# A change to a kernel

A Trainium2 kernel in raw Bass. Each change is traced through the code before it is run; then its result is given, and at the end why.

## The inputs

From the reference program:

~~~python
kernel_name = 'mk_vit_tower_postln_d4_tok_img768_r4_bf567a'
~~~

The reference program's inputs, by name, type and shape:

~~~text
x: float32 [16, 3, 96, 96]
L0_tok_W: float32 [192, 768]
L0_tok_b: float32 [192]
L0_tok_cls_tok: float32 [1, 1, 192]
L0_tok_pos_emb: float32 [1, 37, 192]
L0_attn_W_attn: float32 [192, 576]
L0_attn_b_attn: float32 [576]
L0_attn_W_proj: float32 [192, 192]
L0_attn_b_proj: float32 [192]
L0_ffn_slot_params: float32 [192, 8, 4]
L0_ffn_scale: float32 []
L0_ffn_W_down: float32 [8, 192, 24]
L0_ffn_b_down: float32 [8, 24]
L0_ffn_W_up: float32 [8, 24, 192]
L0_ffn_b_up: float32 [8, 192]
L1_attn_Wq: float32 [192, 192]
L1_attn_bq: float32 [192]
L1_attn_Wk: float32 [192, 192]
L1_attn_bk: float32 [192]
L1_attn_Wv: float32 [192, 192]
L1_attn_bv: float32 [192]
L1_attn_Wp: float32 [192, 192]
L1_attn_bp: float32 [192]
L1_ffn_Wr: float32 [192, 8]
L1_ffn_w1: float32 [8, 192, 768]
L1_ffn_w3: float32 [8, 192, 768]
L1_ffn_w2: float32 [8, 768, 192]
L1_ffn_s1: float32 [192, 768]
L1_ffn_s3: float32 [192, 768]
L1_ffn_s2: float32 [768, 192]
L2_attn_qkv_w: float32 [576, 192]
L2_attn_qkv_b: float32 [576]
L2_attn_out_w: float32 [192, 192]
L2_attn_out_b: float32 [192]
L2_attn_rel_pos_emb: float32 [33, 16]
L2_ffn_Wr: float32 [192, 8]
L2_ffn_br: float32 [8]
L2_ffn_Wgu: float32 [8, 192, 384]
L2_ffn_bgu: float32 [8, 384]
L2_ffn_Wd: float32 [8, 192, 192]
L2_ffn_bd: float32 [8, 192]
L3_attn_w_qkv: float32 [576, 192]
L3_ffn_gate_w: float32 [16, 192]
L3_ffn_w1: float32 [16, 512, 192]
L3_ffn_w2: float32 [16, 192, 512]
L3_ffn_w3: float32 [16, 512, 192]
L3_ffn_sw1: float32 [1024, 192]
L3_ffn_sw2: float32 [192, 1024]
L3_ffn_sw3: float32 [1024, 192]
~~~

## The kernel

This version passes the check below. Parts that the changes do not touch are left out, as marked.

~~~python
from contextlib import ExitStack
import numpy as np
import concourse.bass as bass
from concourse import mybir
F32 = mybir.dt.float32
BF16 = mybir.dt.bfloat16
F16 = mybir.dt.float16
ACT = mybir.ActivationFunctionType
ALU = mybir.AluOpType
AX = mybir.AxisListType
B, T, D, H = 16, 37, 192, 12
HD = D // H
# ... lines 13 to 16 left out
HALF = N // 2
# ... lines 18 to 21 left out
BANK = 512
SPLIT = 256.0
# ... lines 24 to 33 left out
FFN = {1: (6, 8, 6, 128, 1), 2: (0, 8, 2, 96, 2), 3: (8, 16, 4, 128, 1)}
# ... lines 35 to 117 left out
def to_feature_major(nc, src, dst, ident, tag):
    with ExitStack() as ctx:
        sb, ps, sem = alloc(nc, ctx)
        tp = ps(tag + "_tp", [C, 4, BANK])
        ready = sem(tag + "_tp_ready")
        copied = sem(tag + "_tp_copied")
        with nc.Block() as block:
            @block.tensor
            def _(pe):
                for half in range(2):
                    turn_half(pe, src, tp, half, ident, ready)
            @block.scalar
            def _(act):
                for half in range(2):
                    keep_half(act, tp, dst, half, ready, copied)
def turn_half(pe, src, tp, half, ident, ready):
    for c in range(2):
# ... lines 135 to 137 left out
        mm.then_inc(ready, 1)
def keep_half(act, tp, dst, half, ready, copied):
    for c in range(2):
        act.wait_ge(ready, 2 * half + c + 1)
# ... lines 142 to 154 left out
    for half in range(2):
# ... lines 156 to 167 left out
    for half in range(2):
# ... lines 169 to 203 left out
def norm_to_feature_major(nc, h, dst, const, tag, split=None):
    ident = const["ident"]
    with ExitStack() as ctx:
# ... lines 207 to 209 left out
        ready = sem(tag + "_tp_ready")
# ... lines 211 to 220 left out
        with nc.Block() as block:
            @block.tensor
            def _(pe):
                for half in range(2):
                    pe.wait_ge(n.normalised, (half + 1) * (NP // 2))
                    turn_half(pe, h, tp, half, ident, ready)
# ... lines 227 to 237 left out
            def _(act):
                for half in range(2):
# ... lines 240 to 246 left out
                    keep_half(act, tp, dst, half, ready, copied)
# ... lines 248 to 268 left out
def attention(nc, I, layer, h, hT, const, held):
# ... lines 270 to 273 left out
    with ExitStack() as ctx:
# ... lines 275 to 293 left out
        def stage_x(act, j, k):
            for c in range(2):
                act.activation(x_stage[:, k, c, :, :, :],
                               hT[:, c, bass.ds(j * PT, PT)].rearrange("p (b t) -> p b t", b=2)
                               .unsqueeze(2).to_broadcast([C, 2, GH, T]), ACT.Copy).then_inc(x_staged, 1)
        with ExitStack() as pre:
# ... lines 300 to 302 left out
            taken = psem(p + "_product_taken")
# ... lines 304 to 307 left out
            with nc.Block() as block:
# ... lines 309 to 322 left out
                def _(pe):
# ... lines 324 to 327 left out
                    for s in range(4):
                        co, half = s // 2, s % 2
                        for m, name in enumerate(kinds):
# ... lines 331 to 333 left out
                            elif n > 8:
                                pe.wait_ge(taken, n - 8)
# ... lines 336 to 340 left out
                    if rel:
                        pe.wait_ge(taken, 4 * KN)
# ... lines 343 to 351 left out
                def _(act):
                    for j in range(2):
                        stage_x(act, j, j)
                    if not rope:
                        for s in range(4):
                            co, half = s // 2, s % 2
                            for m, name in enumerate(kinds):
# ... lines 359 to 361 left out
                                act.activation(dst[:, co, half * HALF:(half + 1) * HALF],
                                               acc[0:C, n % 8, 0:HALF], ACT.Identity,
                                               bias=bias[:, co, m:m + 1]).then_inc(taken, 1)
# ... lines 365 to 373 left out
                def _(dve):
                    dve.wait_ge(product, 1)
                    dve.tensor_tensor(bp[:, :], bp[:, :], acc[0:PT, 0, 0:D], ALU.add).then_inc(bias_taken, 1)
                    if rope:
                        for s in range(4):
                            co, half = s // 2, s % 2
                            for m in range(2):
                                dst = (qT, kT)[m]
                                for t in range(2):
# ... lines 383 to 386 left out
                                    dve.scalar_tensor_tensor(out, src, bias[:, co, 2 * m + t:2 * m + t + 1],
                                                             table[:, t, :].unsqueeze(1).to_broadcast([C, B // 2, T]),
                                                             ALU.add, ALU.mult).then_inc(taken, 1)
                                dve.wait_ge(taken, s * KN + 2 * m + 2)
                                dve.tensor_tensor(dst[:, co, half * HALF:(half + 1) * HALF], straight[:, m, :],
                                                  turned[:, m, :], ALU.add)
        with ExitStack() as main:
# ... lines 394 to 428 left out
            def stage_k(engine, j, k, done):
                for c in range(2):
                    engine.tensor_tensor(k_blocks[:, k, c, :, :, :],
                                         kT[:, c, bass.ds(j * PT, PT)].rearrange("p (b t) -> p b t", b=2)
# ... lines 433 to 435 left out
            with nc.Block() as block:
                @block.sync
                def _(sp):
# ... lines 439 to 441 left out
                    if rel:
                        for i in range(4):
                            sp.wait_ge(grid_stored[i], 32)
                        def rel_pair(i, k, later):
                            if later:
                                sp.wait_ge(scores, 2 * i + k - 1)
                            for img in range(2):
                                src = bass.AP(grid_dram.tensor, (2 * i + k) * (PT * H * SHIFTS) + img * T * H * SHIFTS + T - 1,
# ... lines 450 to 466 left out
                def _(pe):
# ... lines 468 to 478 left out
                    def score(i, k, later):
# ... lines 480 to 483 left out
                        elif k == 0:
# ... lines 485 to 503 left out
                    def body(i, later, more):
                        for k in range(2):
# ... lines 506 to 516 left out
                            if more:
# ... lines 518 to 529 left out
                            if more and later:
# ... lines 531 to 545 left out
                def _(act):
                    def stage_q(j, k):
                        act.activation(q_stage[:, k, :, :], qT[:, :, bass.ds(j * PT, PT)], ACT.Copy).then_inc(q_staged, 1)
# ... lines 549 to 586 left out
                def _(dve):
# ... lines 588 to 606 left out
                    def add(t, k):
                        dve.wait_ge(y_ready, t + 1)
                        hj = h[:, bass.ds(t, 1), :].rearrange("p a d -> p (a d)")
                        dve.tensor_tensor(hj, hj, y_of(k), ALU.add).then_inc(added, 1)
                    def body(i, later, more):
                        for k in range(2):
# ... lines 613 to 621 left out
                            if more or k == 0:
# ... lines 623 to 636 left out
def soft_mixture(nc, h, unit, unitT, const, held):
    ident = const["ident"]
    with ExitStack() as ctx:
        sb, ps, sem = alloc(nc, ctx)
        slots, scale, down, bdown, up, bup, own_expert, own_image, own_image4 = (
            held["sm_" + n] for n in ("slots", "scale", "down", "bdown", "up", "bup", "own_expert", "own_image", "own_image4"))
# ... lines 643 to 684 left out
        with nc.Block() as block:
# ... lines 686 to 691 left out
            def _(pe):
# ... lines 693 to 726 left out
                for q in range(4):
                    for e in range(2):
                        mm = pe.matmul(t_ps[:, q // 2, (q % 2) * D:(q % 2 + 1) * D], lhsT=masked[:, e, q * 128:(q + 1) * 128],
                                       rhs=up[:, e, :], start=(e == 0), stop=(e == 1))
# ... lines 731 to 824 left out
def router(nc, layer, hT, comb, comb_dram, const, held):
    shared, E, upe, M, per_body = FFN[layer]
# ... lines 827 to 924 left out
def capacity(nc, comb, comb_dram, rows, held):
    E = FFN[1][1]
    PER = 3 * NP - 1
    with ExitStack() as ctx:
        sb, ps, sem = alloc(nc, ctx)
        before = sb("cap_before", [PT, 2, NP, N], BF16)
# ... lines 931 to 939 left out
        with nc.Block() as block:
            @block.sync
            def _(sp):
                def body(i, again):
                    for k in range(2):
                        if again:
                            sp.wait_ge(loaded[k], 16 * i)
                        src = bass.AP(comb_dram.tensor, (2 * i + k) * N, [[0, 128], [1, N]])
                        sp.dma_start(rows[:, bass.ds(1 + 2 * i + k, 1), :].rearrange("p a n -> p (a n)"),
# ... lines 949 to 957 left out
            def _(dve):
                def mask(e, k):
                    row = rows[:, bass.ds(1 + e, 1), :].rearrange("p a n -> p (a n)")
# ... lines 961 to 965 left out
                def body(i, again):
                    for k in range(2):
                        e = 2 * i + k
                        row = rows[0:PT, bass.ds(1 + e, 1), :].rearrange("p a n -> p (a n)")
                        dve.wait_ge(loaded[k], 16 * i + 16)
                        if again:
                            dve.wait_ge(ranked, e - 1)
                        for j in range(NP):
                            own = comb[:, j, bass.ds(e, 1)]
# ... lines 975 to 980 left out
                        if again or k == 1:
# ... lines 982 to 987 left out
            def _(pe):
                pe.wait_ge(ones_ready, 1)
                def body(i, again):
                    for k in range(2):
                        e = 2 * i + k
                        if again:
# ... lines 994 to 1009 left out
def experts(nc, I, layer, h, split, weights_dram, const, rows=None):
    shared, E, upe, M, per_body = FFN[layer]
    p = f"ffn{layer}"
    ring = upe * per_body
    units = shared + E * upe
    bodies = units // ring
    plain = shared // upe
    S = 2 * ring
    rest = D - 128
    WG, WR, WD = 0, 2 * M, 4 * M
    WEND = WD + D
    ALPHA, LIMIT = 1.702, 7.0
    GU = SPLIT * SPLIT
# ... lines 1023 to 1025 left out
    with ExitStack() as ctx:
        sb, ps, sem = alloc(nc, ctx)
        w = sb(p + "_w", [128, ring, WEND])
        w_high = sb(p + "_w_high", [128, ring, WEND], F16)
        w_low = sb(p + "_w_low", [128, ring, WEND], F16)
# ... lines 1031 to 1033 left out
        silu = sb(p + "_silu", [M, 2, HALF])
        up = sb(p + "_up", [M, 2, HALF])
        inner = sb(p + "_inner", [M, 4, HALF])
        high = sb(p + "_inner_high", [M, 4, HALF], F16)
        low = sb(p + "_inner_low", [M, 4, HALF], F16)
        yT = sb(p + "_yT", [C, 2, N])
        gu_ps = ps(p + "_gu_ps", [128, 4, BANK])
        y_ps = ps(p + "_y_ps", [128, 4, BANK])
        loaded = [sem(f"{p}_unit_loaded{k}") for k in range(ring)]
# ... lines 1043 to 1046 left out
        gu = sem(p + "_gate_up_ready")
        taken = sem(p + "_gate_up_taken")
        silued = sem(p + "_silu_ready")
        product = sem(p + "_product_ready")
        ready = sem(p + "_inner_ready")
# ... lines 1052 to 1057 left out
        if clamped:
            gate = sb(p + "_gate", [M, 2, HALF])
            ubias = sb(p + "_ubias", [M, E * upe, 2])
# ... lines 1061 to 1065 left out
            gated = sem(p + "_gate_clamped")
            upped = sem(p + "_up_clamped")
        with nc.Block() as block:
            @block.sync
            def _(sp):
                def load(i, k):
                    sp.dma_start(w[:, k, :], I[p + "_w"][bass.ds(i * ring + k, 1), :, :].rearrange("a p m -> p (a m)")
# ... lines 1073 to 1075 left out
                if clamped:
                    sp.dma_start(ubias[:, :, :], I[p + "_ubias"]).then_inc(small, 16)
                    sp.dma_start(dbias[:, :], I[p + "_dbias"]).then_inc(small, 16)
                    sp.dma_start(combT[:, :], weights_dram).then_inc(small, 16)
                    sp.dma_start(rows[:, 0:per_body, :].rearrange("p e n -> p (e n)"),
                                 bass.AP(weights_dram.tensor, 0, [[0, 128], [1, per_body * N]])).then_inc(first_rows_loaded, 16)
                for k in range(2, ring):
                    load(0, k)
                if clamped:
                    sp.dma_start(rows[:, per_body:, :].rearrange("p e n -> p (e n)"),
                                 bass.AP(weights_dram.tensor, per_body * N, [[0, 128], [1, (E - per_body) * N]])
                                 ).then_inc(rows_loaded, 16)
                elif not given:
                    sp.dma_start(rows[:, plain:, :].rearrange("p e n -> p (e n)"),
                                 bass.AP(weights_dram.tensor, 0, [[0, 128], [1, E * N]])).then_inc(rows_loaded, 16)
                with sp.Fori(1, bodies) as i:
                    for k in range(ring):
                        sp.wait_ge(w_low_ready, (i - 1) * ring + k + 1)
                        load(i, k)
            @block.gpsimd
            def _(pool):
                if plain and not given:
                    pool.memset(rows[:, 0:plain, :], 1.0).then_inc(rows_set, 1)
                if clamped:
                    pool.wait_ge(small, 48)
                    pool.tensor_scalar(ubias[:, :, :], ubias[:, :, :], GU, None, ALU.mult).then_inc(scaled, 1)
                    pool.tensor_scalar(dbias[:, :], dbias[:, :], SPLIT, None, ALU.mult).then_inc(scaled, 1)
                def keep_low(i, n):
                    pool.wait_ge(high_ready, i * S + n + 1)
                    pool.tensor_tensor(low[:, n % 4, :], inner[:, n % 4, :], high[:, n % 4, :],
                                       ALU.subtract).then_inc(low_ready, 1)
                with pool.Fori(0, bodies) as i:
                    for n in range(S):
                        keep_low(i, n)
            @block.tensor
            def _(pe):
                def gate_up(i, n):
                    k, half = n // 2, n % 2
                    cols = slice(half * HALF, (half + 1) * HALF)
                    for m in range(2):
                        out = gu_ps[0:M, 2 * half + m, 0:HALF]
                        first, second = slice(WG + m * M, WG + (m + 1) * M), slice(WR + m * M, WR + (m + 1) * M)
# ... lines 1118 to 1122 left out
                    mm.then_inc(gu, 1)
                def down(i, n, start=False, stop=False):
                    k, half = n // 2, n % 2
                    pe.wait_ge(low_ready, i * S + n + 1)
                    for c in range(2):
                        out = y_ps[0:C, 2 * half + c, 0:HALF]
                        cols = slice(WD + c * C, WD + (c + 1) * C)
                        pe.matmul(out, lhsT=w_high[0:M, k, cols], rhs=high[:, n % 4, :], start=start, stop=False, skip_group_check=True)
                        pe.matmul(out, lhsT=w_high[0:M, k, cols], rhs=low[:, n % 4, :], start=False, stop=False, skip_group_check=True)
                        mm = pe.matmul(out, lhsT=w_low[0:M, k, cols], rhs=high[:, n % 4, :], start=False, stop=stop, skip_group_check=True)
                    mm.then_inc(downed, 1)
                def body(i, again):
                    for n in range(S):
                        if n % 2 == 0:
                            pe.wait_ge(w_low_ready, i * ring + n // 2 + 1)
                        if again or n >= 2:
                            pe.wait_ge(taken, i * S + n - 1)
                        gate_up(i, n)
                        if n >= lag:
                            down(i, n - lag, start=not again and not clamped and n < lag + 2)
                        elif again:
                            down(i - 1, S + n - lag)
                if clamped:
                    pe.wait_ge(scaled, 2)
                    for half in range(2):
                        for c in range(2):
                            pe.matmul(y_ps[0:C, 2 * half + c, 0:HALF], lhsT=dbias[:, c * C:(c + 1) * C],
                                      rhs=combT[:, half * HALF:(half + 1) * HALF], start=True, stop=False,
                                      skip_group_check=True)
                body(0, False)
                with pe.Fori(1, bodies) as i:
                    body(i, True)
                for n in range(S - lag, S):
                    down(bodies - 1, n, stop=n >= S - 2)
                for j in range(NP):
                    if j % 4 == 0:
                        pe.wait_ge(kept, 2 * (j // 4) + 2)
                    for c in range(2):
                        mm = pe.transpose(gu_ps[0:PT, j // 2, (j % 2) * D + c * C:(j % 2) * D + (c + 1) * C],
                                          yT[:, c, j * PT:(j + 1) * PT], ident[0:C, 0:C])
                    mm.then_inc(turned, 1)
            @block.scalar
            def _(act):
                def split_unit(i, k, again):
                    act.wait_ge(loaded[k], 16 * i + 16)
                    if again:
                        act.wait_ge(downed, (i - 1) * S + 2 * k + 2)
                    act.activation(w_high[:, k, :], w[:, k, :], ACT.Copy, scale=SPLIT).then_inc(w_high_ready, 1)
                def keep_high(i, n, again):
                    act.wait_ge(ready, i * S + n + 1)
                    if again or n >= 4:
                        act.wait_ge(downed, i * S + n - 3)
                    act.activation(high[:, n % 4, :], inner[:, n % 4, :], ACT.Copy).then_inc(high_ready, 1)
                def body(i, again, more):
                    for n in range(S):
                        k, half = n // 2, n % 2
                        s = i * S + n
                        if clamped:
                            act.wait_ge(gated, s + 1)
                            act.activation(silu[:, half, :], gate[:, half, :], ACT.Silu, scale=ALPHA / GU).then_inc(silued, 1)
                        else:
                            act.wait_ge(gu, s + 1)
                            act.activation(silu[:, half, :], gu_ps[0:M, 2 * half, 0:HALF], ACT.Silu,
                                           scale=1.0 / GU).then_inc(silued, 1)
                        if n:
                            keep_high(i, n - 1, again)
                        elif again:
                            keep_high(i - 1, S - 1, True)
                        if half == 0:
                            if k + 2 < ring:
                                split_unit(i, k + 2, again)
                            elif more:
                                split_unit(i + 1, k + 2 - ring, True)
                for k in range(2):
                    split_unit(0, k, False)
                body(0, False, True)
                with act.Fori(1, bodies - 1) as i:
                    body(i, True, True)
                body(bodies - 1, True, False)
                keep_high(bodies - 1, S - 1, True)
                act.wait_ge(downed, bodies * S)
                for half in range(2):
                    for c in range(2):
                        act.activation(yT[:, c, half * HALF:(half + 1) * HALF], y_ps[0:C, 2 * half + c, 0:HALF],
                                       ACT.Copy, scale=1.0 / SPLIT).then_inc(kept, 1)
            @block.vector
            def _(dve):
                def split_unit(i, k, again):
# ... lines 1211 to 1230 stand in the diff
                            dve.wait_ge(upped, s + 1)
                            dve.scalar_tensor_tensor(up[:, half, :], silu[:, half, :], 1.0 / (ALPHA * GU), up[:, half, :],
# ... lines 1233 to 1238 stand in the diff
                            dve.wait_ge(taken, s + 1)
                        row = rows[0:M, bass.ds(i * per_body + k // upe, 1), cols].rearrange("p a n -> p (a n)")
                        if again or n >= 4:
                            dve.wait_ge(low_ready, s - 3)
                        dve.tensor_tensor(inner[:, n % 4, :], up[:, half, :], row, ALU.mult).then_inc(ready, 1)
                        if half == 0:
                            if k + 2 < ring:
                                split_unit(i, k + 2, again)
                            elif more:
                                split_unit(i + 1, k + 2 - ring, True)
                for k in range(2):
                    split_unit(0, k, False)
                if plain and not given:
                    dve.wait_ge(rows_set, 1)
# ... lines 1253 to 1258 stand in the diff
                    dve.wait_ge(rows_loaded, 16)
                with dve.Fori(1, bodies - 1) as i:
                    body(i, True, True)
                body(bodies - 1, True, False)
                for q in range(NP // 2):
                    dve.wait_ge(turned, 2 * q + 2)
                    dve.tensor_tensor(h[:, 2 * q:2 * q + 2, :], h[:, 2 * q:2 * q + 2, :],
                                      gu_ps[0:PT, q, 0:2 * D].rearrange("p (a d) -> p a d", a=2), ALU.add).then_inc(added, 1)
def ternary_attention(nc, h, hT, const, held):
    identb = const["identb"]
    with ExitStack() as ctx:
        sb, ps, sem = alloc(nc, ctx)
        W3 = 3 * D
        qT = sb("ta_qT", [C, 2, N], BF16)
        kT = sb("ta_kT", [C, 2, N], BF16)
        tern = sb("ta_tern", [PT, NP, W3], BF16)
        means = sb("ta_means", [128, 3])
        limit = sb("ta_limit", [128, 1])
        out_scale = sb("ta_out_scale", [128, 1])
        ones = const["ones"]
        with ExitStack() as pre:
            psb, pps, psem = alloc(nc, pre)
            w = held["ta_w"]
            wt = psb("ta_wt", [C, 2, W3])
            below = psb("ta_w_below", [C, 2, W3])
            wsum = psb("ta_wsum", [C, 1])
            ws = psb("ta_ws", [128, 1])
            wlim = psb("ta_wlim", [128, 2])
            qkv = psb("ta_qkv", [PT, NP, W3])
            lower = psb("ta_lower", [PT, NP, D], BF16)
            norm1 = psb("ta_norm1", [PT, NP, 3 * H])
            sums = psb("ta_sums", [PT, NP, 3])
            lims = psb("ta_lims", [128, 2, 3])
            acc = pps("ta_acc", [128, 4, BANK])
            stat = pps("ta_stat", [128, BANK])
            trans = pps("ta_trans", [128, 2, 2 * BANK], BF16)
            step = psem("ta_weight_step")
            wsummed = psem("ta_weight_sum_ready")
            projected = psem("ta_projected")
            copied = psem("ta_projection_copied")
            normed = psem("ta_norm_step")
            summed = psem("ta_sums_ready")
            mstep = psem("ta_mean_step")
            tready = psem("ta_ternary_ready")
            turned = psem("ta_transposed")
            tcopied = psem("ta_transposed_copied")
            with nc.Block() as block:
                @block.tensor
                def _(pe):
                    pe.wait_ge(step, 1)
                    pe.matmul(stat[:, 0:1], lhsT=ones[0:C, :], rhs=wsum[:, :], start=True, stop=True).then_inc(wsummed, 1)
                    pe.wait_ge(step, 5)
                    for j in range(NP):
                        if j >= 2:
                            pe.wait_ge(copied, 2 * (j - 1))
                        for part in range(2):
                            for c in range(2):
                                mm = pe.matmul(acc[0:PT, 2 * (j % 2) + part, 0:W3 // 2], lhsT=hT[:, c, j * PT:(j + 1) * PT],
                                               rhs=wt[:, c, part * (W3 // 2):(part + 1) * (W3 // 2)],
                                               start=(c == 0), stop=(c == 1))
                            mm.then_inc(projected, 1)
                    pe.wait_ge(summed, NP)
                    pe.matmul(stat[:, 0:3 * NP], lhsT=ones[0:PT, :], rhs=sums[:, :, :].rearrange("p j a -> p (j a)"),
                              start=True, stop=True).then_inc(wsummed, 1)
                    for a in range(2):
                        pe.wait_ge(tready, a + 1)
                        for c in range(2):
                            if a:
                                pe.wait_ge(tcopied, c + 1)
                            for j in range(NP):
                                mm = pe.transpose(trans[0:C, c, j * PT:(j + 1) * PT],
                                                  tern[:, j, a * D + c * C:a * D + (c + 1) * C], identb[0:PT, 0:PT])
                            mm.then_inc(turned, 1)
                @block.scalar
                def _(act):
                    act.wait_ge(step, 5)
                    for j in range(NP):
                        for part in range(2):
                            act.wait_ge(projected, 2 * j + part + 1)
                            act.activation(qkv[:, j, part * (W3 // 2):(part + 1) * (W3 // 2)],
# ... lines 1339 to 1388 left out
        with ExitStack() as main:
# ... lines 1390 to 1412 left out
            with nc.Block() as block:
                @block.gpsimd
                def _(pool):
                    def body(i, later):
                        for k in range(2):
# ... lines 1418 to 1420 left out
                            pool.tensor_copy(q_stage[:, k, :, :], qT[:, :, bass.ds(j * PT, PT)]).then_inc(staged, 1)
                            for c in range(2):
                                pool.tensor_tensor(k_blocks[:, k, c, :, :, :],
                                                   kT[:, c, bass.ds(j * PT, PT)].rearrange("p (b t) -> p b t", b=2)
# ... lines 1425 to 1452 left out
                def _(dve):
                    dve.memset(s_ps[:, :, :], 0.0).then_inc(cleared, 1)
                    def body(i):
                        for k in range(2):
                            j = 2 * i + k
                            dve.wait_ge(scores, j + 1)
                            dve.tensor_reduce(dsum[:, bass.ds(j, 1)], s_ps[0:SR, k, 0:H * T], AX.X, ALU.add,
                                              apply_absolute_value=True)
                            dve.tensor_copy(dots[:, bass.ds(j, 1), :].rearrange("p a n -> p (a n)"),
# ... lines 1462 to 1494 left out
            with nc.Block() as block:
                @block.tensor
                def _(pe):
                    def value(i, k, later):
# ... lines 1499 to 1501 left out
                        for img in range(2):
                            mm = pe.matmul(v_ps[0:GK, k, img * D:(img + 1) * D], lhsT=const["copy_keys"][:, img, :],
                                           rhs=tern[:, bass.ds(j, 1), 2 * D:3 * D].rearrange("p a d -> p (a d)"),
                                           start=True, stop=True)
                        mm.then_inc(values, 1)
                    def body(i, later, more):
                        for k in range(2):
# ... lines 1509 to 1516 left out
                            if more:
# ... lines 1518 to 1560 left out
                def _(dve):
                    def round_scores(n, k, later):
                        dn = dots[:, bass.ds(n, 1), :].rearrange("p a n -> p (a n)")
# ... lines 1564 to 1579 left out
                    def add(t, k):
                        dve.wait_ge(y_ready, t + 1)
                        hj = h[:, bass.ds(t, 1), :].rearrange("p a d -> p (a d)")
                        dve.scalar_tensor_tensor(hj, y_of(k), out_scale[0:PT, 0:1], hj,
                                                 ALU.mult, ALU.add).then_inc(added, 1)
                    def body(i, later, more):
                        for k in range(2):
                            t = 2 * i + k
                            if more or k == 0:
# ... lines 1589 to 1599 left out
def tower(nc, I, out, last=8):
# ... lines 1601 to 1608 left out
                 "half": sb("half", [C, 2, SP]), "own_head": sb("own_head", [C, HC]),
# ... lines 1610 to 1703 left out
def layouts(x):
# ... lines 1705 to 1742 left out
    def units(gate, up, down, M):
        e, inner = gate.shape[0], gate.shape[2]
        n = inner // M
        gu = np.stack([gate.reshape(e, D, n, M), up.reshape(e, D, n, M)], 3).transpose(0, 2, 1, 3, 4).reshape(e * n, D, 2 * M)
        dn = np.zeros((e * n, 128, D), np.float32)
        dn[:, :M] = down.reshape(e * n, M, D)
        return np.concatenate([gu[:, :128], np.concatenate([gu[:, 128:]] * 2, 1), dn], 2)
# ... lines 1750 to 1753 left out
    gu = x["L2_ffn_Wgu"]
    I2 = gu.shape[2] // 2
    ffn(2, [(gu[:, :, :I2], gu[:, :, I2:], x["L2_ffn_Wd"])])
# ... lines 1757 to 1765 left out
def kernel(**inputs):
# ... lines 1767 to 1771 left out
    I = {n[3:]: nc.dram_tensor(n, a.shape, F32, kind="ExternalInput").ap() for n, a in arrays.items()}
    I["rel_scratch"] = nc.dram_tensor("rel_scratch", (N, H * SHIFTS), F32, kind="Internal").ap()
    for layer in (1, 2, 3):
        I[f"comb_scratch{layer}"] = nc.dram_tensor(f"comb_scratch{layer}", (FFN[layer][1], N), F32, kind="Internal").ap()
# ... lines 1776 to 1779 left out
~~~

## The check

Each version is built for the chip and then run in the instruction-level simulator with its race detector on. The run must end, and the outputs must be finite and agree with the reference within bounds. A version can fail by a data race, a semaphore race, a deadlock, NaN or inf, wrong values, a read of memory that it has not written, or a refusal by the build. The simulator fills memory that was never written with NaN and refuses most reads of bytes that still belong to an earlier tile.

## Change 1, to the kernel above

~~~diff
--- before.py
+++ after.py
@@ -1211,20 +1211,28 @@
                     dve.wait_ge(w_high_ready, i * ring + k + 1)
                     dve.scalar_tensor_tensor(w_low[:, k, :], w[:, k, :], SPLIT, w_high[:, k, :],
                                              ALU.mult, ALU.subtract).then_inc(w_low_ready, 1)
+                def take(i, n, again):
+                    k, half = n // 2, n % 2
+                    s = i * S + n
+                    u = bass.ds(i * ring + k, 1)
+                    dve.wait_ge(gu, s + 1)
+                    if again or n >= 2:
+                        dve.wait_ge(silued, s - 1)
+                        dve.wait_ge(ready, s - 1)
+                    dve.tensor_scalar(gate[:, half, :], gu_ps[0:M, 2 * half, 0:HALF], ubias[:, u, 0], LIMIT * GU,
+                                      ALU.add, ALU.min).then_inc(gated, 1)
+                    dve.tensor_scalar(up[:, half, :], gu_ps[0:M, 2 * half + 1, 0:HALF], ubias[:, u, 1], LIMIT * GU,
+                                      ALU.add, ALU.min).then_inc(taken, 1)
                 def body(i, again, more):
                     for n in range(S):
                         k, half = n // 2, n % 2
                         s = i * S + n
                         cols = slice(half * HALF, (half + 1) * HALF)
-                        dve.wait_ge(gu, s + 1)
                         if clamped:
-                            u = bass.ds(i * ring + k, 1)
-                            if again or n >= 2:
-                                dve.wait_ge(silued, s - 1)
-                            dve.tensor_scalar(gate[:, half, :], gu_ps[0:M, 2 * half, 0:HALF], ubias[:, u, 0], LIMIT * GU,
-                                              ALU.add, ALU.min).then_inc(gated, 1)
-                            dve.tensor_scalar(up[:, half, :], gu_ps[0:M, 2 * half + 1, 0:HALF], ubias[:, u, 1], LIMIT * GU,
-                                              ALU.add, ALU.min).then_inc(taken, 1)
+                            if n + 1 < S:
+                                take(i, n + 1, again)
+                            elif more:
+                                take(i + 1, 0, True)
                             dve.wait_ge(taken, s + 1)
                             dve.tensor_scalar(up[:, half, :], up[:, half, :], -LIMIT * GU, GU, ALU.max, ALU.add).then_inc(upped, 1)
                             dve.wait_ge(silued, s + 1)
@@ -1233,6 +1241,7 @@
                                                      ALU.mult, ALU.mult).then_inc(product, 1)
                             dve.wait_ge(product, s + 1)
                         else:
+                            dve.wait_ge(gu, s + 1)
                             dve.wait_ge(silued, s + 1)
                             dve.scalar_tensor_tensor(up[:, half, :], gu_ps[0:M, 2 * half + 1, 0:HALF], 1.0 / GU, silu[:, half, :],
                                                      ALU.mult, ALU.mult).then_inc(taken, 1)
@@ -1253,6 +1262,7 @@
                 if clamped:
                     dve.wait_ge(scaled, 2)
                 if clamped:
+                    take(0, 0, False)
                     dve.wait_ge(first_rows_loaded, 16)
                 body(0, False, True)
                 if not given:
~~~

### Trace

1. The diff, hunk by hunk.
 - Hunk 1 adds `take(i, n, again)`. It waits on `gu`, `silued` and now `ready`, reads `gu_ps` banks 2·half and 2·half+1 and `ubias`, writes `gate[:, half]` and `up[:, half]`, and increments `gated` and `taken`. In the clamped branch, `body` now issues the take of the next step before finishing step n.
 - Hunk 2 puts `dve.wait_ge(gu, s + 1)` into the unclamped branch.
 - Hunk 3 issues `take(0, 0, False)` after the `scaled` wait and before `first_rows_loaded`.

2. Shapes. The definition of `clamped` is left out. `ubias` is `[M, E * upe, 2]` and is indexed by `i * ring + k`, which covers all units only when `shared` is 0. That is FFN[2] = (0, 8, 2, 96, 2): M=96, ring=4, units=16, bodies=4, S=8, 32 steps in all. `lag` is also left out; `elif again: down(i - 1, S + n - lag)` has a purpose only if it is at least 1.

3. Count of takes. The prologue issues take 0. `body(0, False, True)` issues 1..7 and then `take(1, 0, True)`, which is step 8. For i=1 and 2 the loop issues steps i·8+1 to i·8+8. The last body has `more` False: n=0..6 issue 25..31 and n=7 issues none. The total is 32, each once, so `gated` and `taken` end at 32 as before. The largest prefetched unit is (2+1)·4 = 12 from the loop and 15 in the last body, inside 16. `u` remains a one-wide `bass.ds`, so the scalar operand is still [96, 1].

4. Is `ubias` ready for take 0? Its writer is the `pool.tensor_scalar(...).then_inc(scaled, 1)`, and `dve.wait_ge(scaled, 2)` stands directly before the new call. Take 0 touches no `rows`. It does need `gu` ≥ 1: the tensor engine waits for `scaled` 2, then `w_low_ready` 1, and the vector engine's `split_unit(0, 0)` and `split_unit(0, 1)` come before take 0. No cycle there.

5. Does the earlier take overwrite `gate` while the scalar engine reads it? Take t writes the buffer of step t−2. `dve.wait_ge(silued, s - 1)` with s=t needs t−1 increments, which is Silu of step t−2 done. At t=2 it waits for 1, Silu 0; at t=8, reached from n=7 of body 0, it waits for 7, Silu 6. Closed.

6. Does it overwrite `up` while step t−2 still needs it? Step t−2 last reads `up` in `dve.tensor_tensor(inner..., up..., row...).then_inc(ready, 1)`, the (t−1)th increment of `ready`. The new `dve.wait_ge(ready, s - 1)` waits for exactly that. When take t is issued in step t−1, the inner of t−2 is already in the queue, so this self-wait can be met. For t=1 the buffer is the other half, with no earlier user.

7. Does `silu` get overwritten too early now that `gated` rises a step sooner? Silu of step s writes the slot that the product of s−2 reads. It starts after `gated` ≥ s+1, from take s, now issued in step s−1. Ahead of that the vector engine had passed `dve.wait_ge(product, s + 1)` of step s−2, and take s itself waits for the inner of s−2. So the read of `silu` is complete before `gated` rises: for s=2, product 0 is waited for before take 2 is issued in step 1. The moved increment still carries the order.

8. Step s's own data: `dve.wait_ge(taken, s + 1)` now stands after take s+1. The (s+1)th increment is take s's write to `up`, and all increments come from one engine, whose queue the Trainium skill's PSUM page calls strict FIFO. The wait therefore covers take s even if the count has reached s+2. The max, the `upped` wait, the `silued` wait and the product then run as before on the half that take s+1 does not touch.

9. PSUM. Take s+1 reads banks 2·half and 2·half+1 of its own half. `gate_up` of s+2 writes the other pair, and `gate_up` of s+3 reuses this pair after `taken` ≥ s+2, which is take s+1's second read. The first read increments only `gated`, but stands before the second in the same vector queue, and an unheld wait does not lie between the two; the VectorE page says the next op does not start until the pipe of the former is empty, and warns only that its writes may not be visible, while here the matter is its PSUM reads. The down matmuls write `y_ps`, another tensor. No collision.

10. Deadlock is the main question: in step s the vector engine now blocks on `gu` ≥ s+2 before it makes inner s. `gate_up(s+1)` needs `taken` ≥ s, already given by take s−1. In tensor order it follows `down` of step s−lag, which waits for `low_ready` ≥ s−lag+1. With lag ≥ 1 that is at most s, needing inner s−1 at the latest, issued in the preceding step. Its high half is made by the scalar engine in step s−lag+1, at latest step s, after `gated` ≥ s+1; take s has already supplied that. Closed for any lag of at least 1.

11. Weights for `gate_up(s+1)`. With n+1 even, the unit is (n+1)/2, whose vector split was issued at step s−3. At the wrap, `take(i + 1, 0)` in n=7 needs unit 0 of the next body, split at n=4. The scalar split at step s asks `downed` ≥ s−2, which is down s−3: for `split_unit(1, 0)` at s=4 it is 2, down 1. That down follows `gate_up(1+lag)`, needing `taken` ≥ lag; by step 4 the vector engine has issued takes up to 5, six increments, more than formerly. `keep_high` asks for down of four steps earlier, likewise reached. The early take loosens these waits.

12. The end. At step 31 no take is issued; inner 31 leads to low 31, down 31, `downed` 32 and `kept`. The transposes write `gu_ps` only after `kept`, behind take 31's reads.

13. Unclamped layers: `dve.wait_ge(gu, s + 1)` still precedes the read of `gu_ps[0:M, 2 * half + 1]`, after the same `cols` line, so nothing changes there.

14. Weighing. The riskiest new access is take s+1 writing `up` and `gate` two steps after their last users; `dve.wait_ge(ready, s - 1)` and `dve.wait_ge(silued, s - 1)` order it. The blocking on `gu` one step early closes through the lag of the down products, a value not visible. No fault was found; the forecast is that the version passes.

Verdict before the run: it passes the check (chance of passing: 91 in 100).

### Result

The version passed the check.

## Why change 1 passed

A near version failed with a data race:

~~~text
RaceCondition: Single-core race (core 0)
READ(ffn2_up) without proper synchronization with prior op WRITE(ffn2_up) which is DVE instruction #898, but this READ is only synchronized with DVE instructions through #895.
Prior Instruction I-5812 : DVE TensorScalarPtr out=[dt.float32@ffn2_up_set:[[592, 96], [1, 296]]] in=[dt.float32@ffn2_gu_ps_set+512:[[2048, 96], [1, 296]], dt.float32@ffn2_ubias_set+1:[[32, 96], [2, 1]], 458752] op0=AluOpType.add reverse0=False op1=AluOpType.min reverse1=False apply_transpose=False is_tensor_scalar_addr=False is_scalar_tensor_tensor=False is_tensor_tensor_scan=False negate_second_output=False  update:S[ffn2_gate_up_taken]++1
[cut]
~~~

From that version to this one:

~~~diff
--- before.py
+++ after.py
@@ -1234,4 +1234,5 @@
                             elif more:
                                 take(i + 1, 0, True)
+                            dve.wait_ge(taken, s + 1)
                             dve.tensor_scalar(up[:, half, :], up[:, half, :], -LIMIT * GU, GU, ALU.max, ALU.add).then_inc(upped, 1)
                             dve.wait_ge(silued, s + 1)
~~~

The place most easily broken is the in-place clamp of `up[:, half]`. Its input is now written by `take` one step earlier, with the two writes of the next step's take queued between. `dve.wait_ge(taken, s + 1)` still stands directly before the clamp. Only vector instructions increment `taken`, one per take and in queue order, so count s+1 includes take s's write even when take s+1 has already counted.

The near version differs only in lacking that wait. Its message names a read of `ffn2_up` and a prior write that updates `ffn2_gate_up_taken` with input `ffn2_ubias_set+1`: the second `tensor_scalar` of a take. The read was synchronised only through #895, short of #898. Bank 1 and unit 0 in its inputs make it take 0. The reader's line is cut, but it can only be the clamp: the other readers of `up` stand behind `upped` and `product`, which later vector instructions raise.

The rule is that vector queue order alone does not make a write visible to a later read. The message applies it, and the VectorE page says the DRAIN does not make a same-engine read-after-write safe. That page also reports that one intervening vector op removed the staleness it measured, and two lie between take 0 and its clamp, so harm on a chip from the near version is not shown.

The reverse hazard, take s+1 overwriting `up` or `gate`, is closed by `dve.wait_ge(ready, s - 1)` and `dve.wait_ge(silued, s - 1)`.

The trace in hindsight. The forecast was right. Step 8 decided it: it names the wait the near version lacks and why count s+2 is harmless, though step 14 ranked the overwrite of `up` as riskier.

Step 9 is false in "the next op does not start until the pipe of the former is empty": the VectorE page adds that an op that is not held starts earlier. What holds is that `taken` is incremented by the later of two reads on a strict FIFO queue.

Steps 2, 10 and 11 rested on the left-out `lag`, and step 2 on the left-out `clamped`. The message's `ffn2_ubias` with row 32 confirms layer 2 and 16 units; the pass settles the deadlock doubt for the simulator only. Recounted, the 32 takes and the wait values stand. Step 10's "Closed for any lag of at least 1" is too wide: step 11's six increments cover `taken` ≥ lag only up to a lag of 6, and at 7 down 1 would follow `gate_up` of step 8, which waits for the weights that `split_unit(1, 0)` makes only after down 1. Step 8 lists two waits in the wrong order, without effect: the code waits on `silued` before `upped`.

To carry over. When a producer in an engine's own stream is hoisted one pipeline step ahead, check that a semaphore wait covering that write, or an explicit drain, still stands before its same-engine reader, and that the hoisted write waits for the last reader of the slot it reuses.
